# A change to a kernel

A Trainium2 kernel in Tile. Each change is traced through the code before it is run; then its result is given, and at the end why.

## The inputs

From the reference program:

~~~python
kernel_name = 'mk_adj_preln_d1_adj_256_c98efe'
def setup_inputs(seed: int = 0):
    np.random.seed(seed)
    _w = jnp.asarray
    def _rec_inputs():
        import jax
        import jax.numpy as jnp
        _gk = jax.random.key(seed)
        x = 7.22e-05 + 1 * jax.random.normal(jax.random.fold_in(_gk, 1), (32, 512, 256), jnp.float32)
        _w = (1.0 + jnp.arange(512, dtype=jnp.float32)) ** -0.5
        _w = _w / _w.mean()
        _pij = jnp.clip(0.0625 * _w[:, None] * _w[None, :], 0.0, 1.0)
        _a = jax.random.uniform(jax.random.fold_in(_gk, 2), (32, 512, 512)) < _pij
        _a = jnp.logical_or(_a, jnp.swapaxes(_a, -1, -2))
        _a = jnp.logical_or(_a, jnp.eye(512, dtype=bool))
        _af = _a.astype(jnp.float32)
        adj = _af
        return x, adj
    x, adj = _rec_inputs()
    def _L0_gnn_setup():
        import jax, jax.numpy as jnp
        import numpy as np
        from jax import lax
        DIM = 256
        EPS = 1e-05
        def _bn(h, g, b, m, v):
            scale = g / jnp.sqrt(v + EPS)
            return h * scale[None, :, None] + (b - m * scale)[None, :, None]
        def _conv1d(h, w, pad):
            return lax.conv_general_dilated(h, w, window_strides=(1,), padding=[(pad, pad)], dimension_numbers=('NCH', 'OIH', 'NCH'))
        key = jax.random.key(seed)
        ks = jax.random.split(key, 16)
        bs, n, d = (16, 2048, DIM)
        s = 0.05
        return {'x': jax.random.normal(ks[0], (bs, n, d), jnp.float32), 'mask': jnp.ones((bs, n, n), jnp.float32), 'w_se': jax.random.normal(ks[1], (3, d), jnp.float32) * s, 'b_se': jnp.zeros((3,), jnp.float32), 'conv1_w': jax.random.normal(ks[2], (d, d, 1), jnp.float32) * s, 'bn1_g': jnp.ones((d,), jnp.float32), 'bn1_b': jnp.zeros((d,), jnp.float32), 'bn1_m': jnp.zeros((d,), jnp.float32), 'bn1_v': jnp.ones((d,), jnp.float32), 'conv2_w': jax.random.normal(ks[3], (d, d, 17), jnp.float32) * s, 'bn2_g': jnp.ones((d,), jnp.float32), 'bn2_b': jnp.zeros((d,), jnp.float32), 'bn2_m': jnp.zeros((d,), jnp.float32), 'bn2_v': jnp.ones((d,), jnp.float32), 'w_msg': jax.random.normal(ks[4], (d, d), jnp.float32) * s, 'b_msg': jnp.zeros((d,), jnp.float32), 'w_ih': jax.random.normal(ks[5], (3 * d, 2 * d), jnp.float32) * s, 'b_ih': jnp.zeros((3 * d,), jnp.float32), 'w_hh': jax.random.normal(ks[6], (3 * d, d), jnp.float32) * s, 'b_hh': jnp.zeros((3 * d,), jnp.float32)}
    _L0_gnn_all = _L0_gnn_setup()
    _L0_gnn_in = {k: v for k, v in _L0_gnn_all.items() if k in ('w_se', 'b_se', 'conv1_w', 'bn1_g', 'bn1_b', 'bn1_m', 'bn1_v', 'conv2_w', 'bn2_g', 'bn2_b', 'bn2_m', 'bn2_v', 'w_msg', 'b_msg', 'w_ih', 'b_ih', 'w_hh', 'b_hh', )}
    del _L0_gnn_all
    return {
        "x": x,
        "adj": adj,
        "L0_gnn_w_se": _L0_gnn_in["w_se"],
        "L0_gnn_b_se": _L0_gnn_in["b_se"],
        "L0_gnn_conv1_w": _L0_gnn_in["conv1_w"],
        "L0_gnn_bn1_g": _L0_gnn_in["bn1_g"],
        "L0_gnn_bn1_b": _L0_gnn_in["bn1_b"],
        "L0_gnn_bn1_m": _L0_gnn_in["bn1_m"],
        "L0_gnn_bn1_v": _L0_gnn_in["bn1_v"],
        "L0_gnn_conv2_w": _L0_gnn_in["conv2_w"],
        "L0_gnn_bn2_g": _L0_gnn_in["bn2_g"],
        "L0_gnn_bn2_b": _L0_gnn_in["bn2_b"],
        "L0_gnn_bn2_m": _L0_gnn_in["bn2_m"],
        "L0_gnn_bn2_v": _L0_gnn_in["bn2_v"],
        "L0_gnn_w_msg": _L0_gnn_in["w_msg"],
        "L0_gnn_b_msg": _L0_gnn_in["b_msg"],
        "L0_gnn_w_ih": _L0_gnn_in["w_ih"],
        "L0_gnn_b_ih": _L0_gnn_in["b_ih"],
        "L0_gnn_w_hh": _L0_gnn_in["w_hh"],
        "L0_gnn_b_hh": _L0_gnn_in["b_hh"],
    }
~~~

## The kernel

This version passes the check below. Parts that the changes do not touch are left out, as marked.

~~~python
from contextlib import ExitStack
import concourse.bass as bass
import concourse.tile as tile
from concourse import mybir
from concourse.masks import make_identity
from concourse._compat import with_exitstack
F32 = mybir.dt.float32
BF16 = mybir.dt.bfloat16
AF = mybir.ActivationFunctionType
ALU = mybir.AluOpType
PSUM = bass.MemoryType.PSUM
P = 128
EPS = 1e-5
# ... lines 14 to 20 left out
_COL = {}
# ... lines 22 to 26 left out
G = 4
U = 29
Q = 18
STARTS = (0, 116, 252, 388, 523, 658, 793, 928)
# ... lines 31 to 33 left out
TURNED = 8
LEAD = 9
LONE = 6
HALF = 256
ORDER = (3, 0, 4, 2, 1)
GSCALE = (0.5, -0.5, -1.0 / 6.0, 1.0 / 6.0, 1.0)
@with_exitstack
def kernel_body(
    ctx: ExitStack,
    tc: tile.TileContext,
    x: bass.AP,
    adj: bass.AP,
    vecs: bass.AP,
    b_se: bass.AP,
    b_msg: bass.AP,
    w_se: bass.AP,
    w_msg: bass.AP,
    conv1_w: bass.AP,
    conv2_w: bass.AP,
    w_ih: bass.AP,
    w_hh: bass.AP,
    out: bass.AP,
):
    nc = tc.nc
    B, N, D = x.shape
    NT = N // P
    ND = D // P
    NH, NZ, RV = ND * UG, 2 * ND * UG, ND * (UG + 1)
    def sizes(g):
        nu = STARTS[g + 1] - STARTS[g]
        return nu, ND * nu, 2 * ND * nu, ND * (nu + 1)
    now = 0.0
    LAG = 0.17
    BUSY = 0.5
    HAND = 0.04
    MADE, BORN = {}, {}
    def region(a):
        step = a.ap[0][0]
        size = 1 + sum((c - 1) * s for s, c in a.ap[1:])
        if a.tensor.name in ON_PSUM:
            return 0, P, 0, N
        if a.tensor.name in ON_DRAM or step == 0:
            return 0, 1, a.offset, a.offset + size + step * (a.ap[0][1] - 1)
        p, f = divmod(a.offset, step)
        return p, p + a.ap[0][1], f, f + size
    def met(name, r):
        for k, end in MADE.get(name, {}).items():
            if k[0] < r[1] and r[0] < k[1] and k[2] < r[3] and r[2] < k[3]:
                yield k, end
    def released(name):
        return max([BORN.get(name, 0.0), *MADE.get(name, {}).values()])
    def done(*tiles):
        at = 0.0
        for a in tiles:
            for k, end in met(a.tensor.name, region(a)):
                if k[4]:
                    at = max(at, end + HAND)
        return at
    def after(who, outs, ins):
        at = 0.0
        for a in ins:
            for k, end in met(a.tensor.name, region(a)):
                if k[4]:
                    at = max(at, end if k[5] == who else end + HAND)
        for a in outs:
            at = max(at, BORN.get(a.tensor.name, 0.0))
            for k, end in met(a.tensor.name, region(a)):
                if k[5] != who:
                    at = max(at, end + HAND)
        return at
    def note(who, outs, ins, end):
        for a in ins:
            MADE.setdefault(a.tensor.name, {})[(*region(a), False, who)] = end
        for a in outs:
            r, known = region(a), MADE.setdefault(a.tensor.name, {})
            for k, _ in list(met(a.tensor.name, r)):
                if r[0] <= k[0] and k[1] <= r[1] and r[2] <= k[2] and k[3] <= r[3]:
                    del known[k]
            known[(*r, True, who)] = end
    class Pool:
        def __init__(self, pool, bufs, on_dram=False, on_psum=False):
# ... lines 115 to 117 left out
        def tile(self, shape, dtype, **more):
            t = self.pool.tile(shape, dtype, **more)
            self.made.append(t.tensor.name)
            BORN[t.tensor.name] = self.born
            if self.on_psum:
                ON_PSUM.add(t.tensor.name)
            if self.on_dram:
                ON_DRAM.add(t.tensor.name)
            elif "name" in more:
                ring = self.rings.setdefault(more["name"], [])
                n = more.get("bufs", self.bufs)
                if len(ring) >= n:
                    BORN[t.tensor.name] = released(ring[-n]) + HAND
                ring.append(t.tensor.name)
            return t
        def over(self):
            return max(map(released, self.made)) + HAND
        def free(self, name, bufs=None):
            ring, n = self.rings.get(name, []), bufs or self.bufs
            return released(ring[-n]) + HAND if len(ring) >= n else 0.0
    ON_DRAM, ON_PSUM = set(), set()
    def pool_of(where, name, bufs, **more):
        pool = where.enter_context(tc.tile_pool(name=name, bufs=bufs, **more))
        return Pool(pool, bufs, more.get("space") == bass.MemoryType.DRAM, more.get("space") == PSUM)
    const = pool_of(ctx, "const", 1)
    front = pool_of(ctx, "front", 2)
    cv = pool_of(ctx, "cv", 1)
    dram = pool_of(ctx, "dram", 1, space=bass.MemoryType.DRAM)
# ... lines 146 to 151 left out
    def elements(t):
        n = 1
        for k in t.shape[1:]:
# ... lines 155 to 157 left out
    class Engine:
        def __init__(self, name, engine, fixed, each, tail):
            self.name, self.engine, self.free = name, engine, 0.9
            self.fixed, self.each, self.tail = fixed, each, tail
        def dma_start(self, dst, src, **more):
            run = 4 * min(dst.ap[-1][1], src.ap[-1][1])
            name = "P" if self.name == "POOL" else "H"
            lanes = LANES.setdefault(name, [0.0] * 8)
            at = max(self.free, after("DMA", [dst], [src]), lanes[0])
            if name == "P":
                issue = (1.56 if more else 0.66) if run < 512 else 0.78 if run == 1024 else 0.55
# ... lines 169 to 172 left out
            flow = (self.free + (2.6 if name == "P" else 1.85), 4 * elements(dst) * dst.shape[0] / rate)
            FLOW.append(flow)
# ... lines 175 to 179 left out
                if (arrives, cost) == flow:
                    break
            lanes.pop(0)
            lanes.append(end)
            end += 1.0
            note("DMA", [dst], [src], end)
            self.engine.dma_start(dst, src, **more)
            return end
        def __getattr__(self, op):
# ... lines 189 to 195 stand in the diff
                if self.name == "ACT" and len(some) > 1 and some[1].tensor.name not in ON_PSUM:
                    fixed += 0.025
# ... lines 198 to 204 stand in the diff
    pool, sp = Engine("POOL", nc.gpsimd, 1.1, 0.0003, 0.0), Engine("SP", nc.sync, 0.0, 0.0, 0.0)
    narrow = False
    def on_pe(out, ins, took):
        nonlocal now
        now = max(now, after("PE", [out], ins)) + took
        more = 0.15 if took < 0.1 and elements(out) > P else 0.0
        note("PE", [out], ins, now + 0.163 + more)
    def matmul(ps, lhsT, rhs, **more):
        nonlocal narrow
        few = lhsT.shape[0] < 32
        on_pe(ps, [lhsT, rhs], (0.065 if few else max(0.2235, 0.005 + elements(ps) / 600.0)) + 0.1 * (few != narrow))
        narrow = few
        nc.tensor.matmul(ps, lhsT, rhs, **more)
# ... lines 218 to 226 left out
        nc.tensor.matmul(ps, a, identb, start=True, stop=True)
# ... lines 228 to 232 left out
    def matmul_sum(ps, pairs):
        for i, (lhsT, rhs) in enumerate(pairs):
            matmul(ps, lhsT, rhs, start=(i == 0), stop=(i == len(pairs) - 1))
# ... lines 236 to 238 left out
    def later(t, f):
        LATER.append((t, f))
        LATER.sort(key=lambda e: e[0])
    def settle():
        while LATER:
            LATER.pop(0)[1]()
    STORES = []
    def store_at(t, dst, src):
        todo = [lambda: pool.dma_start(dst, src)]
# ... lines 248 to 250 left out
        STORES.append(run)
        later(t, run)
    def settle_stores():
        while STORES:
            STORES.pop(0)()
    XS, HT, HB, HR, HR_AT, HG, XN, XR = {}, {}, {}, {}, {}, {}, {}, {}
    NORMS, NORM_AT, HTS = {}, {}, []
    scaled = set()
    HD = {b: dram.tile([P, ND, N], F32, name=f"hd{b}") for b in range(B)}
    XD_ = {b: dram.tile([N, D], F32, name=f"xd{b}") for b in range(TURNED, B)}
# ... lines 261 to 263 left out
    def fetch(b, xs=None):
        if xs is None:
            pool_ = prep if b % 2 and b < TURNED else front
            xs = pool_.tile([P, NT, D], F32, name="x_sb" if pool_ is front else "x_odd", bufs=1)
        XS[b] = xs
        step = NT // 2 if b == 0 else NT
        for c in range(0, NT, step):
# ... lines 271 to 273 left out
    def load(b, xs=None):
        if b not in XS:
            fetch(b, xs)
        NORMS[b] = norm(b)
        NORM_AT[b] = done(XS[b])
    def row_free():
        return len(HTS) < 2 or not (HTS[-2] in HR or HTS[-2] is None and turning)
# ... lines 281 to 283 left out
    def load_row(b):
        if b not in HR and row_free():
            HTS.append(b)
            settle_stores()
            HR[b] = front.tile([P, ND, N], F32, name="hT", bufs=2)
            sp.dma_start(HR[b], HD[b])
            HR_AT[b] = done(HR[b])
    def load_graph(b):
        if b < B and b not in HG and begun > b:
            settle_stores()
            HG[b] = front.tile([P, ND, N], F32, name="hTg", bufs=1)
            sp.dma_start(HG[b], HD[b])
    def load_gates(b):
        if b >= B or b in HB:
            return
        settle_stores()
        HB[b] = late.tile([P, ND, N], F32, name="hTb", bufs=2)
        sp.dma_start(HB[b], HD[b])
        HB_AT[b] = done(HB[b])
    def load_conv(b):
        if b < B and b not in XC and evacuated.get(b, 1e9) <= now:
            XC[b] = late.tile([P, ND, N], F32, name="xconv", bufs=2)
            sp.dma_start(XC[b], CD[b])
            XC_AT[b] = done(XC[b])
    def residual(b):
        if b not in XC or b in RES or now < max(XC_AT.get(b, 1e9), HB_AT.get(b, 1e9)):
            return
        dve.tensor_tensor(XC[b], XC[b], HB[b], op=ALU.add)
# ... lines 312 to 316 left out
    def load_sums(b):
        if b < B and b not in XN:
            settle_stores()
# ... lines 320 to 322 left out
            XN_AT[b] = done(XN[b])
    prep_ctx = ExitStack()
    prep = pool_of(prep_ctx, "prep", 1)
# ... lines 326 to 329 left out
    w1 = const.tile([P, ND, D], F32, name="w1")
    sp.dma_start(w1, conv1_w)
    wraw = prep.tile([P, ND, 2, 3, 3, D], F32, name="wraw")
    pool.memset(wraw[:, :, 0, 0, 0, :], 0.0)
    wflat = wraw.rearrange("p i a b c o -> p i (a b c) o")
    wmsg = const.tile([P, ND, D + 3], F32, name="wmsg")
    bmsg = const.tile([P, D + 3], F32, name="bmsg")
    ident = const.tile([P, P], F32, name="ident")
    make_identity(nc, ident)
    identb = const.tile([P, P], BF16, name="identb")
# ... lines 340 to 349 stand in the diff
        rsqrt(rs, vec[:, _COL["bn1_v"] : _COL["bn1_v"] + 2 * ND])
        return rs
    def bn_affine(rs):
        g, bb, m = (vec[:, _COL[f"bn1_{k}"] : _COL[f"bn1_{k}"] + 2 * ND] for k in "gbm")
        sc = const.tile([P, 2 * ND], F32, name="bn_scale")
        sh = const.tile([P, 2 * ND], F32, name="bn_shift")
        dve.tensor_tensor(sc, g, rs, op=ALU.mult)
        t = const.tile([P, 2 * ND], F32, name="bn_t")
        dve.tensor_tensor(t, m, sc, op=ALU.mult)
        dve.tensor_tensor(sh, bb, t, op=ALU.subtract)
# ... lines 360 to 364 left out
        at = input_of(g)
        for b in range(B + 1):
            v = U * b - STARTS[g]
            if 0 <= v <= sizes(g)[0]:
                pool.memset(at[:, : Q if v == sizes(g)[0] else LEAD, :, v : v + 1], 0.0)
                if v > 0:
                    pool.memset(at[:, Q - 1 : Q, :, v - 1 : v], 0.0)
    zeros(0)
    class Graphs:
        def __init__(self):
            self.masks, self.asked = {}, 0
            self.augr = front.tile([P, NT, 4, 32], BF16, name="augr", bufs=1)
            self.augl = front.tile([P, NT, 32], BF16, name="augl", bufs=1)
            pool.memset(self.augr, 0.0)
            pool.memset(self.augl, 0.5)
            self.left = front.tile([P, P], BF16, name="left", bufs=1)
            self.rightb = front.tile([P, N], BF16, name="rightb", bufs=1)
            self.right = front.tile([P, N], F32, name="right", bufs=1)
        def ask(self, more):
            for k in range(self.asked, min(self.asked + more, NT * B)):
                b, c = k // NT, k % NT
                m = self.masks[b, c] = front.tile([P, N], F32, name="m_sb", bufs=4)
                rows = adj[b].rearrange("(k i) m -> i k m", i=32)
                if b < TURNED:
                    sp.dma_start(m, adj[b, c * P : (c + 1) * P, :])
                for g in range(P // 32 if b >= TURNED else 0):
                    at = c * P + 32 * g
                    sp.dma_start(
                        m[32 * g : 32 * g + 32, :].rearrange("i (k j) -> i k j", j=32),
                        rows[:, :, at : at + 32],
                    )
                self.asked = k + 1
    gr = Graphs()
    def norm(b):
        xs = XS[b]
        st = front.tile([P, NT, 6], F32, name="st")
        mv = front.tile([P, NT, 2], F32, name="mv")
# ... lines 402 to 408 stand in the diff
                rsqrt(rstd[:, c + 1 - step : c + 1], mv[:, c + 1 - step : c + 1, 1])
            if c % 2:
# ... lines 411 to 422 stand in the diff
                        xs[:, c, :], xs[:, c, :], rstd[:, c : c + 1], shift[:, c : c + 1],
                        op0=ALU.mult, op1=ALU.add,
                    )
                    yield max(act.free, dve.free) + LAG
                    continue
                act.activation(
                    xs[:, c, :], xs[:, c, :], AF.Identity if b < TURNED else AF.Relu,
                    bias=shift[:, c : c + 1], scale=rstd[:, c : c + 1],
                )
                if c % 2 and c < NT - 1:
                    yield act.free + LAG if b != 1 else 0.0
    def norm_some(b):
        if now < NORM_AT[b] or b in scaled and act.free > now + BUSY:
            return False
        NORM_AT[b] = next(NORMS[b], NORM_AT[b])
        if NORMS[b].gi_frame is None:
# ... lines 439 to 441 left out
    def norm_t(b, d):
        xn = XS[b]
        if d == 0:
            settle_stores()
            HT[b] = front.tile([P, ND, N], F32, name="hT", bufs=2)
        ps = bank()
        for c in range(NT):
# ... lines 449 to 455 left out
    def conv1(g, b, o):
        hT = HT[b] if g == 0 else HR[b]
        v0, at = U * b - STARTS[g], input_of(g)
# ... lines 459 to 461 left out
        ps = bank()
# ... lines 463 to 467 left out
        parts = [
            (slice(LEAD, Q), first, full - first, Q * first),
            (slice(0, LEAD), max(first, 1), min(last + 1, U) - max(first, 1), Q * max(first, 1) - LEAD),
        ]
        for q, v, k, n in parts:
            src = bass.AP(ps.tensor, ps.offset + n - n0, [ps.ap[0], (1, LEAD), (Q, k)])
            act.activation(
                at[:, q, o, v0 + v : v0 + v + k], src, AF.Relu,
                bias=bn1_sh[:, o : o + 1], scale=bn1_sc[:, o : o + 1],
            )
        if last == U:
            act.activation(
                at[:, LEAD : LEAD + N - Q * full, o, v0 + full], ps[:, Q * full - n0 : n1 - n0],
                AF.Relu, bias=bn1_sh[:, o : o + 1], scale=bn1_sc[:, o : o + 1],
            )
    def fives(src, n, rv, new, again=None):
        flat = src.rearrange("p q e -> p (q e)")
        def get(k, some=n):
            return src[:, k : k + 3 * some - 2 : 3, :]
        def sub(dst, a, b):
            if n == 2 and a > 2:
                dve.tensor_tensor(dst, over(a), get(b) if b < 3 else over(b), op=ALU.subtract)
                return
            some = n if a < 3 else n - 1
            dve.tensor_tensor(dst[:, :some, :], get(a, some), get(b, some), op=ALU.subtract)
            if a > 2:
                at = [src[:, 3 * n - 3 + b, :], flat[:, (b - 3) * rv + 1 : (b - 2) * rv + 1]]
                dve.tensor_tensor(
                    dst[:, some, :], flat[:, (a - 3) * rv + 1 : (a - 2) * rv + 1], at[b > 2],
                    op=ALU.subtract,
                )
        def over(k):
            e = src[:, k, :]
            return bass.AP(e.tensor, e.offset, [e.ap[0], (1 - 3 * rv, 2), (1, rv)])
        def less2(dst, a, b):
            dve.scalar_tensor_tensor(dst, a, -2.0, b, op0=ALU.mult, op1=ALU.add)
        d1 = new()
        sub(d1, 3, 1)
        yield d1
        t = new()
        sub(t, 2, 0)
        yield None
        less2(t, t, d1)
        yield t
        if not again:
            t = new()
        sub(t, 4, 2)
        yield None
        less2(t, d1, t)
        yield t
        f2 = new()
        sub(f2, 3, 2)
        yield None
        t = new()
# ... lines 522 to 525 left out
        less2(f2, get(1), f2)
        yield f2
    def fives_alone(src, n, rv, t):
        flat = src.rearrange("p q e -> p (q e)")
        def each(op, ks):
            for m, some in ((slice(0, n - 1), None), (n - 1, flat)):
                def part(k):
                    if k is None:
                        return t[:, m, :]
                    if some is None or k < 3:
                        return src[:, k : k + 3 * n - 5 : 3, :] if some is None else src[:, 3 * n - 3 + k, :]
                    return flat[:, (k - 3) * rv + 1 : (k - 2) * rv + 1]
                op(t[:, m, :], *[part(k) for k in ks])
        def whole(op, ks):
            op(t, *[t if k is None else src[:, k : k + 3 * n - 2 : 3, :] for k in ks])
        def minus(a, b):
            op = lambda dst, x, y: dve.tensor_tensor(dst, x, y, op=ALU.subtract)
            (each if max(k for k in (a, b) if k is not None) > 2 else whole)(op, (a, b))
        def times(by):
            op = lambda dst, x, y: dve.scalar_tensor_tensor(dst, x, by, y, op0=ALU.mult, op1=ALU.add)
            def run(a, b):
                (each if max(k for k in (a, b) if k is not None) > 2 else whole)(op, (a, b))
# ... lines 548 to 554 left out
        ):
            for k, (op, a, b) in enumerate(steps):
                op(a, b)
                yield t if k == len(steps) - 1 else None
    def phases(name, n, rv, bufs):
        t = cv.tile([P, n * RV], F32, name=name, bufs=bufs)
        return t[:, : n * rv].rearrange("p (q e) -> p q e", e=rv)
    def x1_of(where, rv):
        t = where.tile([P, 6 * RV], F32, name="x1", bufs=1)
        return t[:, : 6 * rv].rearrange("p (q e) -> p q e", e=rv)
    def operands(g):
        rv = sizes(g)[3]
        h = h1[:, : Q * rv].rearrange("p (q e) -> p q e", q=Q)
        if g == 0:
            more = iter([cv, prep] * 2)
            firsts = fives(h, 6, rv, lambda: x1_of(next(more), rv), again=True)
        else:
            firsts = fives_alone(h, 6, rv, x1_of(cv, rv))
        for x1 in firsts:
            yield None
            if x1 is not None:
                yield from fives(x1, 2, rv, lambda: phases("x2", 2, rv, 6))
    def ends(x2, rv):
        xd = phases("xd", 2, rv, 2)
        d0 = x2[:, 0, :]
        d02 = bass.AP(d0.tensor, d0.offset, [d0.ap[0], (1, 2), (1, rv)])
        dve.tensor_tensor(
            xd, d02, x2[:, 1:2, :].to_broadcast([P, 2, rv]), op=ALU.subtract
# ... lines 583 to 602 stand in the diff
    FIRST_FAST = 0
    W_BASE, taken = [], 0
    def new_w():
        nonlocal taken
        taken += 1
        return cv.tile([P, ND, D], F32, name="w", bufs=RING)
    def store_w(dst, src):
        later(act.free + 0.3, lambda: pool.dma_start(dst, src))
    def store_sum(dst, a, b):
        def first():
            end = pool.dma_start(dst, a)
            later(end + 4.0, lambda: pool.dma_start(dst, b, accum_op=ALU.add))
# ... lines 615 to 658 stand in the diff
                WS.append(w)
                W_AT.append(act.free + LAG)
                yield 0.0
    def weights_again():
        for m in range(25, 25 * NG):
            W_BASE.append(taken)
            w = {}
            for k in (1,) if m % 25 == LONE else (2, 0, 1):
                yield
                w[k] = new_w()
                sp.dma_start(w[k], WD[m % 25][:, k])
            WS.append(w)
            W_AT.append(done(*(w.values() if isinstance(w, dict) else [w])))
    again = weights_again()
    def load_weights(done):
        while len(WS) >= 25 and taken < done + RING and next(again, 0) is None:
# ... lines 675 to 678 left out
    read = 0
    def sum_all(to=1e9):
        nonlocal summed_to
        while SUMS and summed_to < to:
            summed_to += 1
            SUMS.pop(0)[1]()
    def summed(g):
        nonlocal read
        y = None
        _, nh, nz, _ = sizes(g)
        def columns(name, **more):
            return cv.tile([P, NZ], F32, name=name, **more)[:, :nz]
        def add(dst, a, b, op=ALU.add):
            SUMS.append((sums_at, lambda: dve.tensor_tensor(dst, a, b, op=op)))
        def onto(f, z, op=ALU.add):
            SUMS.append((
                sums_at, lambda: dve.tensor_tensor(y[:, :, f], y[:, :, f], z, op=op)
            ))
        def more(dst, a, k, b, op=ALU.add):
            SUMS.append((
                sums_at, lambda: dve.scalar_tensor_tensor(dst, a, k, b, op0=ALU.mult, op1=op)
            ))
        def both(dst, ps):
            nonlocal bank_at, sums_at
            if len(ps) == 1:
                act.activation(dst, ps[0], AF.Copy)
            else:
                for k, half in enumerate(ps):
                    n = half.shape[-1]
                    act.activation(dst[:, k * n : (k + 1) * n], half, AF.Copy)
# ... lines 709 to 711 left out
        for j1 in ORDER:
# ... lines 713 to 722 left out
            add(z[:, 0, :], z[:, 0, :], n3)
            got = yield
            both(z[:, 2, :], got)
            more(z[:, 2, :], n3, 4.0, z[:, 2, :])
# ... lines 727 to 732 left out
            add(n2, n1, n2, ALU.subtract)
            more(n1, n1, 2.0, n2, ALU.subtract)
            add(zends, zends, n1[:, None, :].to_broadcast([P, 2, nz]))
            more(z[:, 1, :], n3, 2.0, n2)
            read = summed_to + len(SUMS)
            if j1 == 3:
                def first(z=z):
                    nonlocal y
                    y = cv.tile([P, 9 * NZ], F32, name="y")[:, : 9 * nz].rearrange("p (e f n) -> p e f n", e=3, f=3)
                    for f in range(3):
                        later(dve.free + 0.1, lambda f=f: act.activation(
                            y[:, :, f], z, AF.Copy, scale=float(1 << f)
                        ))
                SUMS.append((None, first))
            elif j1 in (0, 4):
                onto(j1 // 2, z)
            else:
                for f in range(3):
                    onto(f, z, ALU.subtract if (f, j1) == (1, 2) else ALU.add)
        SUMS.append((sums_at, lambda: EVAC.extend(
# ... lines 753 to 758 left out
    def evacuate():
# ... lines 760 to 763 left out
        nu, nh, _, _ = sizes(g)
# ... lines 765 to 783 left out
        act.activation(
            part.rearrange("p (u h k) -> p k h u", h=2, k=9),
            ys[:, :, :, c : c + last - first],
            AF.Identity, bias=bn2_sh[:, o : o + 1], scale=bn2_sc[:, o : o + 1],
        )
        PARTS.append(1e9)
# ... lines 790 to 808 left out
    xs = all_operands()
    def operand_some():
# ... lines 811 to 815 left out
        got = next(xs)
        if got is not None:
            X2.append(got)
            X_AT.append(dve.free + LAG)
# ... lines 820 to 823 left out
    def prepare_some():
# ... lines 825 to 827 left out
        prepare_at = next(prepare)
        return True
    def convolution():
        nonlocal at_product, cps, wide, in_product, pair
        def product(ps, *terms, clear=(True, True)):
            for o in range(ND):
                pairs = [
                    (w[k][:, i, o * P : (o + 1) * P], t[:, at + i * (nu + 1) : at + i * (nu + 1) + nu])
                    for k, t, at in terms
                    for i in range(ND)
                ]
                for n, (lhsT, rhs) in enumerate(pairs):
                    matmul(
                        ps[:, o * nu : (o + 1) * nu], lhsT, rhs,
                        start=(n == 0 and clear[o]), stop=(n == len(pairs) - 1),
                        skip_group_check=True,
                    )
        done = None
        def hand():
            nonlocal done, in_product
            in_product = False
            if done is not None:
                got, done = done, None
                sums.send(got)
        for g in range(NG):
            sums = summed(g)
            next(sums)
            nu, nh, nz, rv = sizes(g)
# ... lines 856 to 861 left out
            for n in range(25):
# ... lines 863 to 868 left out
                if late is None and len(WS) >= 25 and len(X2) >= 25 and begun >= TURNED and gathered >= DIRECT and prep.over() <= now + 1.0:
                    late_pools()
                yield lambda: len(X2) > m and len(WS) > m
                for k in (m, m + 1):
                    if 25 <= k < len(X2) and k not in XD and k % 25 != LONE:
                        XD[k] = ends(X2[k], sizes(k // 25)[3])
                        X_AT[k] = dve.free + LAG
                yield max(X_AT[m], W_AT[m], bank_at if g > 0 else 0.0)
                if exp_waits:
                    yield lambda: not exp_waits
                    yield bank_at
# ... lines 880 to 890 stand in the diff
                    if n == LONE:
                        for k in range(2):
                            product(ps[k], (1, x2[:, 1 - k, :], k), clear=(True, False))
                    else:
                        product(ps[0], (2, x2[:, 1, :], 0), clear=(True, False))
                        act.activation(ps[1], ps[0], AF.Copy)
                        yield act.free + LAG
                        load_weights(W_BASE[m] + 1)
                        for k in range(2):
                            product(ps[k], (k, XD[m][:, k, :], 0), clear=(False, False))
                        del XD[m]
                WS[m] = X2[m] = None
                done = ps if g > 0 else [ps]
                if g > 0:
                    later(now + 0.3, hand)
                at_product = m + 1
                yield now
                if g > 0:
                    yield lambda: done is None
            hand()
    def late_pools():
# ... lines 912 to 914 left out
        late.born = prep.over()
        whh = late.tile([P, ND, 3 * D], F32, name="whh")
        wih = late.tile([P, 2 * ND, 3 * D], F32, name="wih")
        sp.dma_start(whh, w_hh)
        sp.dma_start(wih, w_ih)
        wsum = late.tile([P, 3, 3, D], F32, name="wsum")
        tsum = [
            [late.tile([P, n, HALF], F32, name=f"t{k}_{j}") for j, n in enumerate((2, 1, 1))]
# ... lines 923 to 925 left out
    def weight_sums():
        for k, w in enumerate((whh, wih[:, :ND], wih[:, ND:])):
            a11, a12 = w[:, 0, :D], w[:, 1, :D]
            a21, a22 = w[:, 0, D : 2 * D], w[:, 1, D : 2 * D]
            s1, s2, s4 = (wsum[:, k, j, :] for j in range(3))
            dve.tensor_tensor(s1, a21, a22, op=ALU.add)
            dve.tensor_tensor(s2, s1, a11, op=ALU.subtract)
            dve.tensor_tensor(s4, a12, s2, op=ALU.subtract)
            dve.tensor_tensor(a21, a11, a21, op=ALU.subtract)
# ... lines 935 to 938 left out
    def data_sums(b):
        for source, steps in enumerate(((0, 1), (2,))):
            step = T_STEP.get((b, source), 0)
# ... lines 942 to 945 left out
            if sums_free[n > 1] != b or (HB_AT, RES, XN_AT)[k].get(b, 1e9) > now:
# ... lines 947 to 949 left out
            if n == 0:
                dve.tensor_tensor(
                    t13, t[:, :, HALF:], t[:, 0, :].rearrange("p (h n) -> p h n", h=2),
                    op=ALU.subtract,
                )
            elif n == 1:
                dve.tensor_tensor(t2[:, 0], t[:, 1, HALF:], t13[:, 0], op=ALU.subtract)
            else:
                dve.tensor_tensor(t4[:, 0], t[:, 1, :HALF], t2[:, 0], op=ALU.subtract)
            T_STEP[b, source] = step + 1
            if k > 0:
                T_AT[b, n, source] = dve.free + 0.3
    def messages(b, msg, c):
        ps = bank()[:, : D + 3]
        matmul_sum(ps, [(HG[b][:, i, c * P : (c + 1) * P], wmsg[:, i, :]) for i in range(ND)])
        dve.tensor_tensor(msg[:, c, : D + 3], ps, bmsg, op=ALU.add)
        if c % 2:
            m = msg[:, c - 1 : c + 1, :D]
            later(dve.free + 0.3, lambda: act.activation(m, m, AF.Relu))
    def factors(msg):
        augl, augr, v = gr.augl, gr.augr, msg[:, :, D:]
        s = v[:, :, :3]
        sq = front.tile([P, NT, 4], F32, name="sq", bufs=1)
        parts = front.tile([P, NT, 3, 4], BF16, name="parts", bufs=1)
        dve.scalar_tensor_tensor(sq[:, :, :3], s, -1.0, s, op0=ALU.mult, op1=ALU.mult)
        dve.tensor_reduce(v[:, :, 3:4], sq[:, :, :3], axis=mybir.AxisListType.X, op=ALU.add)
        dve.tensor_copy(parts[:, :, 0, :], v)
        dve.tensor_tensor(sq, v, parts[:, :, 0, :], op=ALU.subtract)
        dve.tensor_copy(parts[:, :, 1, :], sq)
        dve.tensor_tensor(parts[:, :, 2, :], sq, parts[:, :, 1, :], op=ALU.subtract)
        dve.tensor_copy(
            augl[:, :, :27].rearrange("p c (k m i) -> p c k m i", k=3, i=3),
            parts[:, :, None, :, :3].to_broadcast([P, NT, 3, 3, 3]),
        )
        dve.tensor_copy(
            augr[:, :, 0, :27].rearrange("p c (k m i) -> p c k m i", k=3, i=3),
            parts[:, :, :, None, :3].to_broadcast([P, NT, 3, 3, 3]),
        )
        dve.tensor_copy(augr[:, :, 0, 27:30], parts[:, :, :, 3])
        dve.tensor_copy(augr[:, :, 1:, :], augr[:, :, :1, :].to_broadcast([P, NT, 3, 32]))
    def factors_t():
        settle_stores()
        ps = bank()
        turn_parts(ps[:, :P], gr.augl.rearrange("p c k -> p (c k)"))
        act.activation(gr.left, ps[:, :P], AF.Copy)
        ps = bank()
        for c in range(NT):
            turn_parts(ps[:, c * P : (c + 1) * P], gr.augr[:, c].rearrange("p r k -> p (r k)"))
        act.activation(gr.rightb, ps, AF.Copy)
    def kernel_exp(at, msg):
# ... lines 1000 to 1006 left out
        for c in range(NT):
            k = slice(32 * c, 32 * c + 30)
            matmul(
                pss[c], gr.left[k, :], gr.rightb[k, :], start=True, stop=True,
                tile_position=(32 * c, 0),
            )
        for c in range(NT):
            act.activation(at[:, c, :], pss[c], AF.Exp, scale=2.0, bias=msg[:, c, D + 3 :])
    def masked(b, at, c):
        if (b, c) not in gr.masks:
            gr.ask(NT * b + c + 1 - gr.asked)
        if b < TURNED:
            m, ps = gr.masks.pop((b, c)), bank()
            for k in range(NT):
                turn(ps[:, k * P : (k + 1) * P], m[:, k * P : (k + 1) * P])
            part = at[:, :, c * P : (c + 1) * P]
            dve.tensor_tensor(part, ps.rearrange("p (k n) -> p k n", k=NT), part, op=ALU.mult)
            later(now + 1.0, lambda: gr.ask(1))
            return
        dve.transpose(gr.right, gr.masks.pop((b, c)))
        if c > 0:
            gr.ask(1)
        dve.tensor_tensor(at[:, c, :], gr.right, at[:, c, :], op=ALU.mult)
    def gather(b, msg, at, d):
        ps = bank()
        matmul_sum(ps, [(msg[:, c, d * P : (d + 1) * P], at[:, c, :]) for c in range(NT)])
        sums = gr.right if d == 0 else at[:, 0, :]
        act.activation(sums, ps, AF.Copy)
        store_at(act.free + 0.4, ND_[b, d], sums)
    XB = x.rearrange("b (k i) d -> b i k d", i=32)
    OB = out.rearrange("b (k i) d -> b i k d", i=32)
# ... lines 1038 to 1048 left out
    def begin(b):
        nonlocal begun, turning
        if b >= TURNED:
            yield lambda: b not in NORMS
            yield NORM_AT[b]
            xs = XS.pop(b)
            pool.dma_start(XD_[b].rearrange("(c p) d -> p c d", p=P), xs)
            yield done(XD_[b])
            xb = xs.rearrange("p c d -> p (c d)").rearrange("p (o n) -> p o n", o=ND)
            for o in range(ND):
                blocks(xb[:, o, :], XD_[b].rearrange("(k i) d -> i k d", i=32), o)
            yield max(done(xb), front.free("hT", 2))
            yield row_free
            HTS.append(None)
            settle_stores()
            HT[b] = front.tile([P, ND, N], F32, name="hT", bufs=2)
# ... lines 1065 to 1080 left out
        HTS.append(None)
# ... lines 1082 to 1129 left out
        at = front.tile([P, NT, N], F32, name="at", bufs=1)
# ... lines 1131 to 1152 left out
    def gates(b):
# ... lines 1154 to 1167 left out
        def products(ps, o, g, ks, then=None, of=None, clear=True):
            sources = ((whh, 0), (wih, 0), (wih, ND))
            of = of or ks
            for k in ks:
                w, at = sources[k]
                for i in range(ND):
                    matmul(
                        ps, w[:, at + i, cols(o, g)], hT[:, i, :] if k == 0 else x_in[2 * k - 2 + i],
                        start=(clear and k == of[0] and i == 0), stop=(k == of[-1] and i == ND - 1),
                        skip_group_check=True,
# ... lines 1178 to 1183 left out
        def mix_next(r, ps_n, z, o, s):
            MIXED[0] += 1
            act.activation(
                r[:, s], ps_n[:, s], AF.Tanh,
                bias=vec[:, _COL["b_ih"] + 2 * ND + o : _COL["b_ih"] + 2 * ND + o + 1],
# ... lines 1189 to 1220 left out
        def store(y, o, s):
            for g in range(P // 32):
                at = slice(32 * g, 32 * g + 32)
                dst = OB[b][:, s.start // 32 : s.stop // 32, o * P + 32 * g : o * P + 32 * g + 32]
                src = y[at, s].rearrange("i (k j) -> i k j", j=32)
# ... lines 1226 to 1254 left out
        def unit(o):
# ... lines 1256 to 1273 left out
            halves, r_made = [], []
# ... lines 1275 to 1300 left out
            if fast:
# ... lines 1302 to 1319 left out
                def given(i, g):
# ... lines 1321 to 1406 left out
                def new(k, i, end, ps_h=ps_h, o=o):
                    matmul(
                        ps_h, wih[:, k * ND + i, cols(o, 2)], x_in[2 * k + i],
                        start=False, stop=end, skip_group_check=True,
                    )
# ... lines 1412 to 1421 left out
            if not fast:
# ... lines 1423 to 1437 left out
                else:
                    parts = []
# ... lines 1440 to 1493 left out
        for n, some in sorted(first, key=lambda e: e[0]):
# ... lines 1495 to 1601 left out
    now = max(5.0, done(ident))
    keep_warm(16)
    load(0)
    while 0 in NORMS:
# ... lines 1606 to 1626 left out
        at = (b - 2) * NT * D
# ... lines 1628 to 1667 left out
_OUT = ((32, 512, 256), "float32")
# ... lines 1669 to 1673 left out
def kernel(**inputs):
# ... lines 1675 to 1679 left out
    given = {k: _np.asarray(v) for k, v in inputs.items()}
# ... lines 1681 to 1696 left out
    for name, a in sent.items():
        a = _np.ascontiguousarray(a)
        arrays[f"in_{name}_dram"] = a
        args.append(nc.dram_tensor(f"in_{name}_dram", a.shape, _mybir.dt.from_np(a.dtype), kind="ExternalInput").ap())
    shape, dtype = _OUT
    args.append(nc.dram_tensor("out_0_dram", shape, _mybir.dt.from_np(_np.dtype(dtype)), kind="ExternalOutput").ap())
# ... lines 1703 to 1706 left out
~~~

## The check

Each version is built for the chip and then run in the instruction-level simulator with its race detector on. The run must end, and the outputs must be finite and agree with the reference within bounds. A version can fail by a data race, a semaphore race, a deadlock, NaN or inf, wrong values, a read of memory that it has not written, or a refusal by the build. The simulator fills memory that was never written with NaN and refuses most reads of bytes that still belong to an earlier tile. Tile gives a tile its slot at its first write; tiles of one tag take their slots in the order in which the code first writes them, while other ready work may be reordered; a deadlock over slots is found when the kernel is built. The race detector takes semaphore waits and drains, with what follows from them, as order. Queue order serves between TensorE's matmuls and transposes, except in the row-tile case below; on another engine it does not order a compute instruction's write after an earlier compute instruction's read, whatever the distance. It also counts as data races, when nothing orders them, two engines on one PSUM bank and 32-partition quadrant, reads included; two matmuls from different row tiles of one tiling mode into one bank and quadrant; and two Pool instructions in which different Q7 cores both read or both write the same 16 partitions, the cores being counted from each operand's start partition. A wait on an engine's compute instruction covers its earlier compute instructions. Most reads of SBUF or PSUM bytes last written under another tensor's name are refused, padding included.

## Change 1, to the kernel above

~~~diff
--- before.py
+++ after.py
@@ -189,7 +189,8 @@
             def issue(*tiles, **more):
                 some = [t for t in tiles if hasattr(t, "ap")]
                 given = [v for k, v in more.items() if k in ("bias", "scale") and hasattr(v, "ap")]
-                at = max(self.free, after(self.name, some[:1], some[1:] + given))
+                outs = some[:1] + [v for k, v in more.items() if k == "accum_out"]
+                at = max(self.free, after(self.name, outs, some[1:] + given))
                 wide = some[0].ap[-1][0] > 8 and self.name == "ACT"
                 each = self.each * (1.95 if wide else 1.0)
                 fixed = 0.04 if op == "memset" else self.fixed
@@ -198,7 +199,8 @@
                 if len(some) > 1 and some[0].dtype == some[1].dtype == BF16:
                     each = 0.3 * each
                 self.free = at + fixed + each * max(elements(t) for t in some) + 0.1 * len(given)
-                note(self.name, some[:1], some[1:] + given, self.free + self.tail)
+                self.free += 0.2 * (len(outs) - 1)
+                note(self.name, outs, some[1:] + given, self.free + self.tail)
                 getattr(self.engine, op)(*tiles, **more)
             return issue
     dve, act = Engine("DVE", nc.vector, 0.066, 0.00106, 0.115), Engine("ACT", nc.scalar, 0.05, 0.00087, 0.12)
@@ -340,10 +342,13 @@
     dve.tensor_copy(identb, ident)
     mhalf = const.tile([P, 4], F32, name="mhalf")
     pool.memset(mhalf, -0.5)
-    def rsqrt(dst, var):
+    def rsqrt(dst, var, scale=None):
         n = dst.shape[-1]
         t = front.tile([P, 4], F32, name="veps")
-        dve.tensor_scalar(t[:, :n], var, EPS, None, op0=ALU.add)
+        if scale is None:
+            dve.tensor_scalar(t[:, :n], var, EPS, None, op0=ALU.add)
+        else:
+            dve.tensor_scalar(t[:, :n], var, scale, EPS, op0=ALU.mult, op1=ALU.add)
         pool.tensor_tensor(dst, t[:, :n], mhalf[:, :n], op=ALU.pow)
     def bn_scales():
         rs = const.tile([P, 2 * ND], F32, name="bn_rs")
@@ -402,7 +407,25 @@
         rstd = front.tile([P, NT], F32, name="rstd")
         shift = front.tile([P, NT], F32, name="shift")
         step = NT // 2 if b == 0 else NT
-        for c in range(NT):
+        if G <= b < TURNED:
+            sq = prep.tile([P, D], BF16, name="sq_out", bufs=1)
+            less, sums = mv[:, :, 0], st[:, :, 0]
+            for c in range(NT):
+                act.activation(xs[:, c, :], xs[:, c, :], AF.Copy, accum_out=sums[:, c : c + 1])
+                yield act.free if c % 2 else 0.0
+            dve.tensor_scalar(less, sums, -1.0 / D, None, op0=ALU.mult)
+            yield dve.free + 0.2
+            for c in range(NT):
+                act.activation(
+                    sq, xs[:, c, :], AF.Square, bias=mv[:, c, 0:1], accum_out=mv[:, c, 1:2]
+                )
+                yield act.free if c % 2 else 0.0
+            rsqrt(rstd, mv[:, :, 1], 1.0 / D)
+            yield done(rstd) + 0.3
+            dve.tensor_tensor(shift, less, rstd, op=ALU.mult)
+            scaled.add(b)
+            yield dve.free + 0.2
+        for c in range(0 if G <= b < TURNED else NT):
             dve.bn_stats(st[:, c, :], xs[:, c, :])
             dve.bn_aggr(mv[:, c, :], st[:, c, :])
             if (c + 1) % step == 0:
@@ -411,12 +434,13 @@
                 yield done(rstd) + 0.3 if c == NT - 1 and b != 1 else 0.0
         for c0 in range(0, NT, step):
             k = slice(c0, c0 + step)
-            dve.scalar_tensor_tensor(
-                shift[:, k], mv[:, k, 0], -1.0, rstd[:, k], op0=ALU.mult, op1=ALU.mult
-            )
-            if b != 1:
-                scaled.add(b)
-            yield dve.free + 0.2 if b != 1 else 0.0
+            if b not in scaled:
+                dve.scalar_tensor_tensor(
+                    shift[:, k], mv[:, k, 0], -1.0, rstd[:, k], op0=ALU.mult, op1=ALU.mult
+                )
+                if b != 1:
+                    scaled.add(b)
+                yield dve.free + 0.2 if b != 1 else 0.0
             for c in range(c0, c0 + step):
                 if b == 0 and c % 2:
                     dve.tensor_scalar(
@@ -583,20 +607,28 @@
         )
         return xd
     WD = [dram.tile([P, 3, ND, D], F32, name=f"wd{n}") for n in range(25)]
-    def taps_of(get, new, inplace):
+    def taps_of(src, new, inplace, parts):
+        def get(k, s):
+            return src[:, s, k] if len(src.shape) == 4 else src[:, s, :, k]
         t = new()
-        dve.scalar_tensor_tensor(t, get(1), 2.0, get(0), op0=ALU.mult, op1=ALU.add)
-        dve.scalar_tensor_tensor(t, get(2), 4.0, t, op0=ALU.mult, op1=ALU.add)
+        for s in parts:
+            dve.scalar_tensor_tensor(t[:, s], get(1, s), 2.0, get(0, s), op0=ALU.mult, op1=ALU.add)
+            dve.scalar_tensor_tensor(t[:, s], get(2, s), 4.0, t[:, s], op0=ALU.mult, op1=ALU.add)
+            yield None
         yield t
-        yield get(0)
-        yield get(2)
+        yield get(0, slice(0, 2 * ND))
+        yield get(2, slice(0, 2 * ND))
         t = new()
-        dve.tensor_tensor(t, get(0), get(1), op=ALU.subtract)
-        dve.tensor_tensor(t, t, get(2), op=ALU.add)
+        for s in parts:
+            dve.tensor_tensor(t[:, s], get(0, s), get(1, s), op=ALU.subtract)
+            dve.tensor_tensor(t[:, s], t[:, s], get(2, s), op=ALU.add)
+            yield None
         yield t
-        s = t if inplace else new()
-        dve.scalar_tensor_tensor(s, get(1), 2.0, t, op0=ALU.mult, op1=ALU.add)
-        yield s
+        u = t if inplace else new()
+        for s in parts:
+            dve.scalar_tensor_tensor(u[:, s], get(1, s), 2.0, t[:, s], op0=ALU.mult, op1=ALU.add)
+            yield None
+        yield u
     WS, W_AT = [], []
     RING = 6
     PLAIN = 1
@@ -615,44 +647,34 @@
         later(act.free + 0.3, first)
     def weights_first():
         nonlocal copies
-        outer = [
-            taps_of(
-                lambda k, i=i: wraw[:, i, :, :, k, :],
-                lambda i=i: prep.tile([P, 2, 3, D], F32, name=f"g{i}", bufs=1),
-                True,
+        outer = taps_of(
+            wraw.rearrange("p i a b c o -> p (i a) b c o"),
+            lambda: prep.tile([P, 2 * ND, 3, D], F32, name="g", bufs=1),
+            True, (slice(0, ND), slice(ND, 2 * ND)),
+        )
+        yield done(wraw) - 2.0
+        for j1 in ORDER:
+            g = next(outer)
+            while g is None:
+                yield 0.0
+                g = next(outer)
+            inner = taps_of(
+                g, lambda: prep.tile([P, 2 * ND, D], F32, name="gg", bufs=2),
+                False, (slice(0, 2 * ND),),
             )
-            for i in range(ND)
-        ]
-        for j1 in ORDER:
-            g = []
-            for i, o in enumerate(outer):
-                if j1 == ORDER[0]:
-                    yield done(wraw) - 2.0
-                g.append(next(o))
-                yield 0.0
-            inner = [
-                taps_of(
-                    lambda k, i=i: g[i][:, :, k, :],
-                    lambda i=i: prep.tile([P, 2, D], F32, name=f"gg{i}", bufs=2),
-                    False,
-                )
-                for i in range(ND)
-            ]
             for j2 in ORDER:
-                gg = []
-                for i in range(ND):
-                    gg.append(next(inner[i]))
+                gg = next(inner)
+                while gg is None:
                     yield 0.0
+                    gg = next(inner)
                 copies = True
                 yield dve.free + 0.1
                 copies = False
                 W_BASE.append(taken)
                 w = [new_w(), new_w()]
                 for k in range(2):
-                    for i in range(ND):
-                        act.activation(
-                            w[k][:, i, :], gg[i][:, k, :], AF.Copy, scale=GSCALE[j1] * GSCALE[j2]
-                        )
+                    half = gg.rearrange("p (i a) o -> p i a o", a=2)[:, :, k, :]
+                    act.activation(w[k], half, AF.Copy, scale=GSCALE[j1] * GSCALE[j2])
                     store_w(WD[len(WS)][:, k], w[k])
                 if len(WS) != LONE:
                     store_sum(WD[len(WS)][:, 2], w[0], WD[len(WS)][:, 1])
@@ -880,11 +902,20 @@
                 w, x2 = WS[m], X2[m]
                 if g == 0:
                     ps = cps.tile([P, N], F32, name="ps_c")[:, :nz]
-                    d0, d1, d2 = (x2[:, 0, :], 0), (x2[:, 1, :], 0), (x2[:, 0, :], 1)
-                    product(ps[:, :nh], *[(0, *d0)][n == LONE :], (1, *d1))
-                    hand()
-                    yield now
-                    product(ps[:, nh:], *[(0, *d1)][n == LONE :], (1, *d2))
+                    for o in range(ND):
+                        pairs = [(k, i) for k in range(n == LONE, 2) for i in range(ND)]
+                        for k, i in pairs:
+                            t = x2[:, k, i * (nu + 1) : i * (nu + 1) + nu]
+                            matmul(
+                                bass.AP(ps.tensor, ps.offset + o * nu, [ps.ap[0], (nh, 2), (1, nu)]),
+                                w[k][:, i, o * P : (o + 1) * P],
+                                bass.AP(t.tensor, t.offset, [t.ap[0], (1 - rv if k else rv, 2), (1, nu)]),
+                                start=(k, i) == pairs[0], stop=(k, i) == pairs[-1],
+                                skip_group_check=True,
+                            )
+                        if o == 0:
+                            hand()
+                            yield now
                 else:
                     in_product = True
                     ps = [bank_[:, :nh] for bank_ in pair]
~~~

### Trace

1. The hunks, in the diff's order.
- `issue`: `outs` gains `accum_out`, and `self.free` gains 0.2 for each accumulator. This is the timing model only.
- `rsqrt`: an optional `scale` becomes a two-op `tensor_scalar` on `veps`.
- `norm`, first part: for `G <= b < TURNED` (b = 4..7), ACT sums go into `st[:, :, 0]` and square sums into `mv[:, c, 1:2]`. There is a new `sq_out` tile in `prep`, 512 bytes. The `bn_stats` loop is skipped for those b.
- `norm`, second part: the `shift[:, k]` write now sits under `if b not in scaled`.
- `taps_of`: works over slices of a merged (i a) axis.
- `weights_first`: one `g` and one `gg` tag replace two of each, with one activation per `w[k]`.
- `convolution`, g == 0: one matmul writes two column ranges of `ps_c`.

2. `issue`. `more.items()` yields the accumulator AP, and `region` needs only `a.ap`, `a.offset` and `a.tensor.name`. Does this alter a wait? The calls to `after` and `note` only feed the estimated clock that orders the code. Tile tracks the dependencies itself, so this closes.

3. `rsqrt` with a scale. `t = var * (1/256) + EPS`, then `pow` with -0.5 on GpSimd. The operand `mv[:, :, 1]` is [128, 4] with step 2, in SBUF, and `veps` is [128, 4]. Legal.

4. The new branch, b = 4. The first pass writes `xs` in place with `AF.Copy` and puts row sums in `st[:, c, 0]`. Then `less = -sum/256` is written to `mv[:, :, 0]`. The Square pass reads `bias=mv[:, c, 0:1]`, written by that DVE op, and accumulates the sum of (x - mean)^2 in `mv[:, c, 1]`. The Trainium skill's page on ScalarE activation tables says the accumulator adds the fp32 results, so the bf16 `sq` is not what gets summed. `shift = less * rstd = -mean * rstd` covers all four columns in one op. The values are right for b = 4..7. `sq_out` has one slot, and each new tile of it waits for the earlier Squares, which need no data from the later tile, so a cycle is unlikely.

5. The `shift` write, with trips by hand. `N` = 512 and `P` = 128, so `NT` = 4. The line `step = NT // 2 if b == 0 else NT` gives 2 for b = 0 and 4 otherwise.
- b = 4: `scaled` already holds 4. The guarded write is skipped, and the branch has written `shift` whole.
- b = 2, 3 and 8 up: one trip, c0 = 0. `b not in scaled` is true and `shift[:, 0:4]` is written.
- b = 1: one trip, and 1 is never added. `shift[:, 0:4]` is written.
- b = 0: `range(0, NT, step)` gives c0 = 0 and c0 = 2. In trip c0 = 0, `scaled` starts empty (`scaled = set()`), so `shift[:, 0:2]` is written. Then `if b != 1: scaled.add(b)` adds 0.
- b = 0, trip c0 = 2: `if b not in scaled` is now false, so `shift[:, 2:4]` is not written.

6. Is anything able to write those two columns or remove 0 from the set before the second trip? `shift` is a fresh `front.tile([P, NT], F32, name="shift")` in this call. Its writers are the branch for b = 4..7, not taken, and the guarded op. Between the trips batch 0's generator yields to the loop `while 0 in NORMS`, which touches neither `scaled` nor `shift`. The old code wrote `shift[:, k]` unconditionally in both trips.

7. Are the columns read? In trip c0 = 2 the inner loop runs c = 2 and 3. For c = 2, `act.activation(xs[:, c, :], ..., bias=shift[:, c : c + 1], scale=rstd[:, c : c + 1])` reads `shift[:, 2:3]`. For c = 3, `if b == 0 and c % 2` sends it to `dve.tensor_scalar` with `shift[:, 3:4]`. Both read unwritten bytes. Batch 0 runs first (`load(0)`, then `while 0 in NORMS`), so this `shift` tile is the first of its tag, in a slot of the long-lived `front` pool. The bytes have never been written, and the simulator's fill there is NaN. This holds on every schedule.

8. `taps_of`, outer. The source is `p (i a) b c o` = [128, 4, 3, 3, 256], five dims, so `get(k, s)` is `src[:, s, :, k]` = [128, 2, 3, 256] for each part. It matches `t[:, s]` of the [128, 4, 3, 256] tile. Both parts of `t` are written before `yield t`. Inner: the source is 4-D, `src[:, s, k]` is [128, 4, 256] and matches `gg`. The None yields are consumed by the `while g is None` and `while gg is None` loops.

9. Space and slots. Old `g0` + `g1` = 2 × 6144 = 12288 bytes, and new `g` = 4·3·256·4 = 12288. Old `gg0` and `gg1`, two slots of 2048 each, total 8192, while new `gg` is 2 × 4096 = 8192. The only growth is the 512 bytes of `sq_out`. At j1 = 1 the outer result overwrites `g` in place after all readers for j1 = 2 have been issued, which Tile orders.

10. `half` is [128, 2, 256] with index `i * 2 + k` on the merged axis, the same data as the old `gg[i][:, k, :]`. It matches `w[k]`.

11. The convolution, g = 0: nu = 116, nh = 232, nz = 464 and rv = 2·117 = 234. The output ranges start at `o * 116` and 232 past that, and the last column is 463, inside one 512-column bank. For k = 0 the moving blocks are x2[0] and, at +rv, x2[1]. For k = 1 they are x2[1] and, at 1 - rv, x2[0] shifted by one. These equal the old (d0, d1) and (d1, d2). For n == LONE only k = 1 remains, and `start` falls on (1, 0). The o = 1 start clears the bank's bits after the o = 0 group has finished, and clears no data. This closes.

12. Weighing. The rewritten taps, copies and convolution hold. The guard on `shift` fails with certainty on batch 0: columns 2 and 3 are read without ever having been written, early in the run. NaN in `xs` would only follow from that read. The expected first failure is the read of never-written memory, with NaN as the other way the same fault could be reported.

Verdict before the run: it reads memory that it has not written, or goes out of bounds (chance of passing: 3 in 100).

### Result

The version read memory that it had not written, or went out of bounds.

~~~text
RuntimeError: Attempt to read data for sbuf tensor shift_316 (id: 25) accessed memory that's uninitialized
~~~

## Trying a fix

Steps 5 to 7 found this fault. The tensor `shift_316` in the message is batch 0's `shift` tile: `scaled.add(b)` in trip c0 = 0 makes `if b not in scaled` skip `shift[:, 2:4]` in trip c0 = 2. The guard has to test the branch that really wrote `shift`.

~~~diff
--- before.py
+++ after.py
@@ -435,5 +435,5 @@
         for c0 in range(0, NT, step):
             k = slice(c0, c0 + step)
-            if b not in scaled:
+            if not G <= b < TURNED:
                 dve.scalar_tensor_tensor(
                     shift[:, k], mv[:, k, 0], -1.0, rstd[:, k], op0=ALU.mult, op1=ALU.mult
~~~

Batch 0 now writes two columns of `shift` in each of its two trips, and batches 4 to 7 still keep the whole `shift` that their own branch wrote. The patch adds no tile and no bytes. What remains is what the first fault hid: the accumulator path of batches 4 to 7, the merged taps, and the two-range matmuls of the convolution. The trace's checks of these hold, so a pass is likely. Chance of passing: 85 in 100.

The patched version passed the check.

The run confirms that testing `G <= b < TURNED` cures the missing write, with no wait added and no part of the change given up; the patched version was not run on a chip. Batch 0 gets back the write and the `yield` of its second trip, as before the change. The pass covers the accumulator branch, the merged taps and the two-range matmuls together, so it proves none of them alone.

## Why change 1 failed

The rule is the checker's, for a bias or scalar operand such as `shift` here: no read of bytes that were never written. Before the change it was kept because the write of `shift[:, k]` ran in every trip. The guard reused a set with another job, telling `norm_some` that scaling had begun. By the code, a chip would use whatever bytes lay there as the shift of chunks 2 and 3 of batch 0, so it would be harmed too (not run).

The trace in hindsight. Steps 5 to 7 decided it, and they hold. The failing run shows a refused read of unwritten bytes but names neither batch nor instruction; the pass after one changed condition ties the fault to that guard. Step 6 leaned partly on left-out lines, and the runs are in keeping with it. The failing version was built, so its shapes and its space were accepted, but the run stopped at the read and does not show that the values of steps 4, 8, 10 and 11 are right. The patched version keeps the branch, the taps, `sq_out` and the convolution as the change wrote them, and its pass agrees with those steps taken together, without singling any out.

To carry over. When a formerly unconditional write is put under a flag that the same loop sets, run the loop for the case that makes more than one trip, and list which slices each trip still writes before they are read.
